# A change to a kernel

A Trainium2 kernel in Tile for eight cores. Each change is traced through the code before it is run; then its result is given, and at the end why.

## The inputs

From the reference program:

~~~python
kernel_name = 'mk_metaformer_d1_conv_nchw96_cbf418'
~~~

The reference program's inputs, by name, type and shape, before any split over the cores:

~~~text
x: bfloat16 [4, 96, 256, 256]
L0_conv_Wv: bfloat16 [96, 96]
L0_conv_bv: bfloat16 [96]
L0_conv_Wqk: bfloat16 [192, 96]
L0_conv_bqk: bfloat16 [192]
L0_conv_Wm1: bfloat16 [2, 256]
L0_conv_bm1: bfloat16 [256]
L0_conv_Wm2: bfloat16 [256, 3]
L0_conv_bm2: bfloat16 [3]
L0_conv_Wdw: bfloat16 [96, 1, 5, 5]
L0_conv_bdw: bfloat16 [96]
L0_conv_Wp: bfloat16 [96, 96]
L0_conv_bp: bfloat16 [96]
L0_ffn_W1: bfloat16 [384, 96]
L0_ffn_b1: bfloat16 [384]
L0_ffn_W2: bfloat16 [96, 384]
L0_ffn_b2: bfloat16 [96]
~~~

## The kernel

This version passes the check below. Parts that the changes do not touch are left out, as marked.

~~~python
import numpy as np
import concourse.bass as bass
from concourse import mybir
from concourse.replica_groups import get_cc_xor_peer_info
BF = mybir.dt.bfloat16
F16 = mybir.dt.float16
F32 = mybir.dt.float32
I16 = mybir.dt.int16
ALU = mybir.AluOpType
ACT = mybir.ActivationFunctionType
AX = mybir.AxisListType
C = 96
HID = 384
NB = 16
T = 2048
SCALE = 32.0 ** -0.5
CHUNKS = [(s,) for s in range(16)]
EARLY = {"x", "sqa", "rb", "vc", "q", "k", "vt", "P", "am", "av", "ar", "at", "rf", "rbf", "Rb"}
MAGIC = 1.5 * 2.0 ** 31
def input_shard_spec():
    return {"x": (("core_a", "core_b"), None, None, None)}
def _consts():
# ... lines 23 to 25 left out
    rel = np.stack([np.repeat(v, 15), np.tile(v, 15)]).astype(np.float32)
# ... lines 27 to 38 left out
def kernel(tc, ins, outs):
# ... lines 40 to 53 left out
    with es:
        cp = es.enter_context(tc.tile_pool(name="consts", bufs=1))
        pp = es.enter_context(tc.tile_pool(name="psum", bufs=1, space=bass.MemoryType.PSUM))
        dp = es.enter_context(tc.tile_pool(name="dram", bufs=1, space=bass.MemoryType.DRAM))
        def W(shape, dt, tag, bufs=1):
            return (wpb if tag in EARLY else pools["late"]).tile(shape, dt, name=tag, tag=tag, bufs=bufs)
        def PS(tag="mm", bufs=3, shape=(128, 512), dt=F32):
            return pp.tile(list(shape), dt, name=tag, tag=tag, bufs=bufs)
        ident = cp.tile([128, 128], BF, name="ident")
        idf16 = cp.tile([128, 128], F16, name="idf16")
        sel = cp.tile([128, 16, 32], BF, name="sel")
        flag = cp.tile([128, 1], F32, name="flag")
        nflag = cp.tile([128, 1], F32, name="nflag")
        ones = cp.tile([128, 1], BF, name="ones")
        pools = {}
        wpb = es.enter_context(tc.tile_pool(name="early", bufs=1))
        def load_rows(dst, i0, n):
            xi = x[0]
            if i0 + n <= 126:
                nc.sync.dma_start(dst, xi[:, bass.ds(hh * 128 + (2 + i0), n), :])
            elif i0 >= 126:
                nc.sync.dma_start(dst, xi[:, bass.ds(hh * (-128) + (128 + i0 - 126), n), :])
            else:
                k = 126 - i0
                load_rows(dst[:, 0:k], i0, k)
                load_rows(dst[:, k:n], 126, n - k)
# ... lines 80 to 83 left out
        stage_pool = tc.tile_pool(name="stage", bufs=1)
        sp = stage_pool.__enter__()
        idst = sp.tile([128, 128], F32, name="idst")
# ... lines 87 to 93 left out
        for nm, key, bkey, r0 in (("q", "L0_conv_Wqk", "L0_conv_bqk", 0), ("k", "L0_conv_Wqk", "L0_conv_bqk", 96), ("v", "L0_conv_Wv", "L0_conv_bv", 0)):
            raw = sp.tile([C, C], BF, name="raw" + nm)
            nc.sync.dma_start(raw[:], ins[key][r0:r0 + C, :])
            s = sp.tile([C, 1], F32, name="rs" + nm)
            nc.vector.tensor_reduce(s[:], raw[:], AX.X, ALU.add)
            nc.vector.tensor_scalar(s[:], s[:], -1.0 / C, None, op0=ALU.mult)
            cen = sp.tile([C, C], F16, name="cen" + nm)
# ... lines 101 to 103 left out
            w = cp.tile([128, C], F16, name="wT" + nm)
            nc.vector.memset(w[C:128, :], 0.0)
            nc.vector.tensor_copy(w[:C, :], ps[:])
            br = sp.tile([C + 1, C], BF, name="br" + nm)
# ... lines 108 to 110 left out
        rawp = sp.tile([C, C], BF, name="rawp")
# ... lines 112 to 114 left out
        wpT = cp.tile([128, C], BF, name="wpT")
        nc.vector.memset(wpT[C:128, :], 0.0)
        nc.vector.tensor_copy(wpT[:C, :], ps[:])
        bdw = sp.tile([C, 1], BF, name="bdw")
        nc.sync.dma_start(bdw[:], ins["L0_conv_bdw"][:].rearrange("(o a) -> o a", a=1))
        bpr = sp.tile([C, 1], BF, name="bpr")
# ... lines 121 to 123 left out
        cvec = cp.tile([C, 1], F32, name="cvec")
        nc.vector.tensor_tensor(cvec[:], ps[:], bpr[:], op=ALU.add)
        def q_mul_tile(dst_f16, src):
            nc.vector.tensor_copy(dst_f16, src)
            nc.vector.tensor_scalar(dst_f16.bitcast(I16), dst_f16.bitcast(I16), MAGIC, MAGIC, op0=ALU.add, op1=ALU.subtract)
        w1T = cp.tile([128, HID], F16, name="w1T")
        nc.vector.memset(w1T[C:128, :], 0.0)
        w2T = cp.tile([128, 3, C], F16, name="w2T")
        for i in range(3):
            r = sp.tile([128, C], BF, name="w1r%d" % i)
            nc.sync.dma_start(r[:], ins["L0_ffn_W1"][i * 128:(i + 1) * 128, :])
            rq = sp.tile([128, C], F16, name="w1q%d" % i)
# ... lines 136 to 139 left out
        r = sp.tile([C, HID], BF, name="w2r")
        nc.sync.dma_start(r[:], ins["L0_ffn_W2"][:, :])
        rq = sp.tile([C, HID], F16, name="w2q")
# ... lines 143 to 147 left out
        b1 = cp.tile([128, 3], F32, name="b1")
        b2 = cp.tile([C, 1], F32, name="b2")
        b1r = sp.tile([128, 3], BF, name="b1r")
        nc.sync.dma_start(b1r[:], ins["L0_ffn_b1"][:].rearrange("(i p) -> p i", p=128))
        b1h = sp.tile([128, 4], F16, name="b1h")
        nc.vector.tensor_copy(b1h[:, 0:3], b1r[:])
        b2r = sp.tile([C, 1], BF, name="b2r")
# ... lines 155 to 160 left out
        relt = sp.tile([2, 225], F32, name="relt")
        nc.sync.dma_start(relt[:], d_rel[:, :])
        wm1r = sp.tile([2, 256], BF, name="wm1r")
        nc.sync.dma_start(wm1r[:], ins["L0_conv_Wm1"][:, :])
        wm1 = sp.tile([2, 256], F32, name="wm1")
        nc.vector.tensor_copy(wm1[:], wm1r[:])
        bm1r = sp.tile([128, 2], BF, name="bm1r")
        nc.sync.dma_start(bm1r[:], ins["L0_conv_bm1"][:].rearrange("(i p) -> p i", p=128))
        bm1 = sp.tile([128, 2], F32, name="bm1")
        nc.vector.tensor_copy(bm1[:], bm1r[:])
        wm2r = sp.tile([128, 2, 3], BF, name="wm2r")
        nc.sync.dma_start(wm2r[:], ins["L0_conv_Wm2"][:, :].rearrange("(i p) h -> p i h", p=128))
        wm2 = sp.tile([128, 2, 3], F16, name="wm2")
        nc.vector.tensor_copy(wm2[:], wm2r[:])
        bm2r = sp.tile([128, 3], BF, name="bm2r")
        nc.sync.dma_start(bm2r[:], ins["L0_conv_bm2"][:].partition_broadcast(128))
        hid = sp.tile([128, 2, 15, 15], F32, name="hid")
        for i in range(2):
            ps = PS(shape=(128, 225))
            nc.tensor.matmul(ps[:], wm1[:, i * 128:(i + 1) * 128], relt[:], start=True, stop=True)
            nc.scalar.activation(hid[:, i].rearrange("p a b -> p (a b)"), ps[:], ACT.Relu, bias=bm1[:, i:i + 1])
        h8 = sp.tile([128, 2, 2, 8, 15, 8], F16, name="h8")
        for b0 in range(8):
            nc.vector.tensor_copy(h8[:, 0, :, b0], hid[:, :, :, b0:b0 + 8])
            nc.vector.tensor_tensor(h8[:, 1, :, b0], hid[:, :, :, b0:b0 + 8], h8[:, 0, :, b0], op=ALU.subtract)
        mc = sp.tile([128, 64], F32, name="mc")
        mr_ = sp.tile([128, 64], F32, name="mr_")
        nc.sync.dma_start(mc[:], d_samec[:, :])
        nc.sync.dma_start(mr_[:], d_diffr[:, :])
        BT = cp.tile([128, 4, 3, 64], F16, name="BT")
        def bias_table():
            psb = PS(shape=(64, 64, 3))
            for n in range(64):
                ny, nx = n // 8, n % 8
                for i in range(4):
                    nc.tensor.matmul(psb[:, n, :], h8[:, i // 2, i % 2, 7 - nx, 7 - ny:15 - ny, :].rearrange("p a b -> p (a b)"), wm2[:, i % 2, :], start=(i == 0), stop=(i == 3))
            bsum = sp.tile([128, 64, 3], F32, name="bsum")
            nc.vector.tensor_tensor(bsum[:64], psb[:], bm2r[:64].unsqueeze(1).to_broadcast([64, 64, 3]), op=ALU.add)
            psb = PS(shape=(128, 64, 3))
            nc.tensor.matmul(psb[64:128].rearrange("p n h -> p (n h)"), idst[:64, :64], bsum[:64].rearrange("p n h -> p (n h)"), start=True, stop=True)
            nc.vector.tensor_copy(bsum[64:128], psb[64:128])
            bh = sp.tile([128, 3, 64], F32, name="bh")
            bt3 = sp.tile([128, 3, 64], F32, name="bt3")
            rowf = sp.tile([128, 64], F32, name="rowf")
            nc.vector.tensor_scalar(rowf[:], mr_[:], flag[:, 0:1], None, op0=ALU.mult)
            nc.vector.tensor_scalar(rowf[:], rowf[:], -1.0, 1.0, op0=ALU.mult, op1=ALU.add)
            nc.vector.tensor_copy(bh[:], bsum[:].rearrange("p n h -> p h n"))
            b3 = [128, 3, 64]
            both = sp.tile([128, 64], F32, name="both")
            nc.vector.tensor_tensor(both[:], mc[:], rowf[:], op=ALU.mult)
            nc.vector.tensor_scalar(BT[:, 0], bh[:], 1.0 / SCALE, None, op0=ALU.mult)
            nc.vector.tensor_tensor(both[:], both[:], rowf[:], op=ALU.subtract)
            nc.vector.tensor_scalar(both[:], both[:], 100.0 / SCALE, None, op0=ALU.mult)
            nc.vector.tensor_scalar(mc[:], mc[:], 100.0 / SCALE, -100.0 / SCALE, op0=ALU.mult, op1=ALU.add)
            nc.vector.tensor_scalar(rowf[:], rowf[:], 100.0, -100.0, op0=ALU.mult, op1=ALU.add)
            nc.vector.tensor_tensor(bt3[:], bh[:], rowf[:].unsqueeze(1).to_broadcast(b3), op=ALU.add)
            nc.vector.tensor_scalar(BT[:, 2], bt3[:], 1.0 / SCALE, None, op0=ALU.mult)
            nc.vector.tensor_copy(BT[:, 1], mc[:].unsqueeze(1).to_broadcast(b3))
            nc.vector.tensor_copy(BT[:, 3], both[:].unsqueeze(1).to_broadcast(b3))
        sels = sp.tile([128, 16, 32], F32, name="sels")
        nc.sync.dma_start(sels[:].rearrange("p a b -> p (a b)"), d_sel[:, :])
        nc.vector.tensor_copy(sel[:], sels[:])
        wdr = sp.tile([C, 5, 5], BF, name="wdr")
        nc.sync.dma_start(wdr[:].rearrange("c a b -> c (a b)"), ins["L0_conv_Wdw"][:, 0, :, :].rearrange("c a b -> c (a b)"))
        Z = [dp.tile([C, 6, 20, 16, 2], BF, name="Zd%d" % i) for i in range(2)]
        def put_z(i, w):
            wi = sp.tile([C, 6, 20, 16, 2], BF, name="wi%d" % i)
            for pq in range(2):
                nc.vector.tensor_copy(wi[:, :, :, :, pq], w[:, pq:pq + 6])
            nc.sync.dma_start(Z[i][:].rearrange("c d r s q -> c (d r s q)"), wi[:].rearrange("c d r s q -> c (d r s q)"))
        wz = sp.tile([C, 7, 20, 16], BF, name="wz")
# ... lines 232 to 239 left out
        CW = cp.tile([128, 3, 32, 128], BF, name="CWt")
        def load_cw(zt, r0, r1, g0=0, g1=32):
            for c_ in range(3):
                for par in range(2):
                    p0 = c_ * 40 + par
                    for t in range(3):
                        d = 3 - 2 * (t - 1) - par
                        m0 = c_ * 32
                        src = zt[:, d, r0:r1].rearrange("(g c) r s q -> c r g (s q)", c=3)[c_]
                        nc.sync.dma_start(CW[p0 + 2 * r0:p0 + 2 * r1 - 1:2, t, g0:g1, m0:m0 + 32], src[:, g0:g1])
        def late_taps():
            wl = sp.tile([C, 7, 20, 16], BF, name="wl")
            nc.vector.tensor_copy(wl[:].rearrange("c d r s -> c (d r s)"), wz[:].rearrange("c d r s -> c (d r s)"))
            for (r, s) in ((14, 10), (14, 11), (15, 11), (12, 12), (13, 12), (13, 13)):
                nc.vector.tensor_scalar(wl[:, :, r, s], wl[:, :, r, s], nflag[:C, 0:1], None, op0=ALU.mult)
            wfl = sp.tile([C, 5, 5], F32, name="wfl")
            nc.vector.tensor_scalar(wfl[:], wdr[:], flag[:C, 0:1], None, op0=ALU.mult)
            for (r, s, dy) in ((12, 10, 4), (11, 11, 4), (12, 11, 3), (15, 12, 1), (16, 12, 0), (15, 13, 0)):
                for dx in range(5):
                    d = 5 - dx
                    nc.vector.tensor_tensor(wl[:, d, r, s:s + 1], wl[:, d, r, s:s + 1], wfl[:, dy, dx:dx + 1], op=ALU.add)
            put_z(1, wl)
            stage_pool.__exit__(None, None, None)
            pools["late"] = es.enter_context(tc.tile_pool(name="late", bufs=1, reuse_waits="tile"))
        Vd = dp.tile([C, 132, 2, 130], BF, name="Vd")
        CVd = [dp.tile([C, 16, 2, 128], BF, name="CVd%d" % u) for u in range(8)]
        r1d = [dp.tile([16, 128], F16, name="r1d%d" % s) for s in range(17)]
        r2d = [dp.tile([16, 128], F16, name="r2d%d" % s) for s in range(16)]
        Rd = [dp.tile([C, 64], BF, name="Rd%d" % s) for s in range(16)]
        chunk_of = {b: c for c, bs in enumerate(CHUNKS) for b in bs}
        mine = [nc.dram_tensor("mine%d" % c, [C, len(bs) * T], BF) for c, bs in enumerate(CHUNKS)]
        every = [nc.dram_tensor("every%d" % c, [8, C, len(bs) * T], BF) for c, bs in enumerate(CHUNKS)]
        mhalf = cp.tile([128, 16], F32, name="mhalf")
        nc.vector.memset(mhalf[:], -0.5)
        xs_t = [cp.tile([128, T], F16, name="xs%d" % i) for i in range(2)]
        ao_t = [cp.tile([128, 8, 256], BF, name="ao%d" % i) for i in range(5)]
        cv_t = [cp.tile([128, 8, 2, 128], BF, name="cv%d" % i) for i in range(1)]
        xe = cp.tile([128, 1024], F16, name="xe")
        tt_t = [cp.tile([128, T], F16, name="tt%d" % i) for i in range(2)]
        ci_t = cp.tile([128, 32, 130], BF, name="ci")
        for t_ in xs_t + [xe]:
            nc.gpsimd.memset(t_[C:128, :].bitcast(F32), 0.0)
            nc.gpsimd.memset(t_[C:C + 1, :], 1.0)
        def clear_pads():
            nc.gpsimd.memset(CW[:].rearrange("p a b c -> p (a b c)").bitcast(F32), 0.0)
            nc.gpsimd.memset(ci_t[96:128].rearrange("p a b -> p (a b)").bitcast(F32), 0.0)
            for t_ in ao_t:
                nc.gpsimd.memset(t_[C:128].rearrange("p a b -> p (a b)").bitcast(F32), 0.0)
            for t_ in cv_t:
                nc.gpsimd.memset(t_[C:128].rearrange("p a b c -> p (a b c)").bitcast(F32), 0.0)
            for t_ in tt_t:
                nc.gpsimd.memset(t_[C:128, :].bitcast(F32), 0.0)
        cen = cp.tile([C, C], F16, name="cen")
        nc.vector.tensor_scalar(cen[:], idf16[:C, :C], 1.0 / C, None, op0=ALU.subtract)
        def evac(e, o, i):
            if e == "v":
                nc.vector.tensor_copy(o, i)
            else:
                nc.scalar.activation(o, i, ACT.Copy)
        class Stats:
            def __init__(self, xt, sq, nch, eps, dtile, tag):
                self.__dict__.update(xt=xt, sq=sq, nch=nch, eps=eps, dt=dtile, tag=tag)
            def mm(self):
                self.st = st = PS(shape=(128, 2, self.nch))
                for c in range(self.nch):
                    sl = slice(c * 128, (c + 1) * 128)
                    nc.tensor.matmul(st[:, 0, c:c + 1], self.xt[:, sl], ones[:C, :], start=True, stop=True)
                    nc.tensor.matmul(st[:, 1, c:c + 1], self.sq[:, sl], ones[:C, :], start=True, stop=True)
            def small(self):
                nch, tag, st = self.nch, self.tag, self.st
                m = W([128, 16], F32, tag + "m", 2)
                v = W([128, 16], F32, tag + "v", 2)
                self.rr = rr = W([128, 32], F16, tag + "r", 2)
                nc.vector.tensor_scalar(m[:, :nch], st[:, 0, :], 1.0 / C, None, op0=ALU.mult)
                nc.vector.tensor_tensor(v[:, :nch], m[:, :nch], m[:, :nch], op=ALU.mult)
                nc.vector.scalar_tensor_tensor(v[:, :nch], st[:, 1, :], 1.0 / C, v[:, :nch], op0=ALU.mult, op1=ALU.subtract)
                nc.vector.tensor_scalar(v[:, :nch], v[:, :nch], 0.0, self.eps, op0=ALU.max, op1=ALU.add)
                nc.gpsimd.tensor_tensor(rr[:, :nch], v[:, :nch], mhalf[:, :nch], op=ALU.pow)
            def fin(self):
                k = self.nch
                tp = PS(shape=(32, 128), dt=F16)
                nc.tensor.transpose(tp[:k, :], self.rr[:, :k], idf16[:])
                ts = W([32, 128], F16, self.tag + "t", 2)
                nc.vector.tensor_copy(ts[:k, :], tp[:k, :])
                nc.sync.dma_start(self.dt[0:k, :], ts[:k, :])
        def vtile():
            vc = W([C, 2216], BF, "vc", 1)
            def view(o):
                return vc[:, o:o + 2080].rearrange("c (r q i) -> c r q i", q=2, i=130)
            return vc, view
        def v_store(vc, view, n, dst_rows):
            nc.gpsimd.tensor_copy(view(0)[:, :n, :, 1:3], view(129)[:, :n, :, 0:2])
            v = view(0)
            nc.gpsimd.tensor_copy(v[:, :n, 0, 0:1], v[:, :n, 0, 2:3])
            nc.gpsimd.tensor_copy(v[:, :n, 1, 0:1], v[:, :n, 1, 1:2])
            nc.gpsimd.tensor_copy(v[:, :n, 0, 129:130], v[:, :n, 0, 128:129])
            nc.gpsimd.tensor_copy(v[:, :n, 1, 129:130], v[:, :n, 1, 127:128])
            for (i0, k0, m) in dst_rows:
                nc.gpsimd.dma_start(Vd[:, i0:i0 + m].rearrange("c r q i -> c (r q i)"), vc[:, k0 * 260:(k0 + m) * 260])
        class Ln1:
            def __init__(self, loads, nrows, dtile, xs):
                self.n = nrows * 256
                self.dt, self.xs, self.nrows = dtile, xs, nrows
                if loads[0][1] - 2 in (0, 8):
                    self.xt = first_x[(loads[0][1] - 2) // 8]
                    return
                self.xt = W([C, T], BF, "x", 3)
                xv = self.xt[:, :self.n].rearrange("c (r w) -> c r w", w=256)
                for (k, i0, m) in loads:
                    load_rows(xv[:, k:k + m], i0, m)
            def square(self):
                sq = W([C, T], BF, "sqa", 1)
                nc.gpsimd.tensor_tensor(sq[:, :self.n], self.xt[:, :self.n], self.xt[:, :self.n], op=ALU.mult)
                self.st = Stats(self.xt, sq, self.n // 128, 1e-6, self.dt, "a")
            def fin(self):
                self.st.fin()
                self.rb = rb = W([C, T], F16, "rb", 2)
                nch = self.n // 128
                nc.sync.dma_start(rb[:, :self.n], self.dt[0:nch, :].rearrange("a b -> (a b)").partition_broadcast(C))
            def apply(self):
                n = self.n
                x3 = self.xt[:, :n].rearrange("c (r w) -> c r w", w=256)
                r3 = self.rb[:, :n].rearrange("c (r w) -> c r w", w=256)
                o3 = self.xs[:C, :n].rearrange("c (w r x) -> c r w x", w=32, x=8)
                def win(a):
                    return a[:, :, 4:252].rearrange("c r (w x) -> c r w x", x=8)
                nc.vector.tensor_tensor(o3[:, :, 0:31, :], win(x3), win(r3), op=ALU.mult)
                nc.vector.tensor_tensor(o3[:, :, 31, 0:4], x3[:, :, 252:256], r3[:, :, 252:256], op=ALU.mult)
                nc.vector.tensor_tensor(o3[:, :, 31, 4:8], x3[:, :, 0:4], r3[:, :, 0:4], op=ALU.mult)
        class Edge(Ln1):
            def __init__(self):
                Ln1.__init__(self, ((0, 0, 2), (2, 130, 2)), 4, r1d[16], xe)
            def v(self):
                vc, view = vtile()
                for k in range(2):
                    ps = PS(shape=(C, 512))
                    nc.tensor.matmul(ps[:].rearrange("c (r w x) -> c r w x", r=2, x=8), wT["v"][:], self.xs[:, 0:1024].rearrange("c (w r x) -> c r w x", w=32, x=8)[:, 2 * k:2 * k + 2], start=True, stop=True)
                    evac("a", view(3)[:, 2 * k:2 * k + 2, :, 0:128].rearrange("c r q i -> c r i q"), ps[:].rearrange("c (r i q) -> c r i q", r=2, q=2))
                v_store(vc, view, 4, ((0, 0, 2), (130, 2, 2)))
        class Band(Ln1):
            def __init__(self, s):
                self.s = s
                self.qkt = [None, None]
                Ln1.__init__(self, ((0, 2 + 8 * s, 8),), 8, r1d[s], xs_t[s % 2])
            def qk(self, hf):
                qk = self.qkt[hf] = {}
                for nm in ("q", "k"):
                    t_ = W([C, 1024], BF, nm, 2)
                    for e in range(2):
                        ps = PS(shape=(C, 512))
                        nc.tensor.matmul(ps[:], wT[nm][:], self.xs[:, hf * 1024 + e * 512:hf * 1024 + (e + 1) * 512], start=True, stop=True)
                        evac("a", t_[:, e * 512:(e + 1) * 512], ps[:])
                        yield
                    qk[nm] = t_
            def vpoly(self):
                xw = self.xs[:].rearrange("c (w r x) -> c r w x", w=32, x=8)
                vc, view = vtile()
                for k in range(4):
                    ps = PS(shape=(C, 512))
                    nc.tensor.matmul(ps[:].rearrange("c (r w x) -> c r w x", r=2, x=8), wT["v"][:], xw[:, 2 * k:2 * k + 2], start=True, stop=True)
                    evac("a", view(3)[:, 2 * k:2 * k + 2, :, 0:128].rearrange("c r q i -> c r i q"), ps[:].rearrange("c (r i q) -> c r i q", r=2, q=2))
                    yield
                v_store(vc, view, 8, ((2 + 8 * self.s, 0, 8),))
            def vtok(self):
                self.vt = vt = W([128, 16, C], BF, "vt", 2)
                for j0 in range(0, 16, 5):
                    nj = min(5, 16 - j0)
                    ps = PS(shape=(128, 5, C))
                    for j in range(nj):
                        nc.tensor.matmul(ps[:, j, :], self.xs[:, (j0 + j) * 128:(j0 + j + 1) * 128], wT["v"][:], start=True, stop=True)
                    evac("v", vt[:, j0:j0 + nj, :], ps[:, :nj, :])
                    yield
            def scores(self, hf):
                if hf == 0:
                    self.P = W([128, 3, 16, 64], BF, "P", 2)
                P, qk = self.P, self.qkt[hf]
                sps = [PS("s", 3, shape=(128, 8, 64)) for _ in range(3)]
                e0 = 2 if self.s == NB - 1 else 0
                for h in range(3):
                    nc.tensor.matmul(sps[h][:], idf16[:], BT[:, e0, h, :].unsqueeze(1).to_broadcast([128, 8, 64]), start=True, stop=False, skip_group_check=True)
                    if hf == 1:
                        nc.tensor.matmul(sps[h][:, 7], idf16[:], BT[:, e0 + 1, h, :], start=False, stop=False, skip_group_check=True)
                yield
                for j in range(8):
                    if j == 4:
                        yield
                    for w2 in range(2):
                        c0 = (2 * j + w2) * 64
                        for h in range(3):
                            nc.tensor.matmul(sps[h][w2 * 64:(w2 + 1) * 64, j, :], qk["k"][32 * h:32 * h + 32, c0:c0 + 64],
                                             qk["q"][32 * h:32 * h + 32, c0:c0 + 64], start=False, stop=True, skip_group_check=True)
                for h in range(3):
                    nc.scalar.activation(P[:, h, hf * 8:hf * 8 + 8, :], sps[h][:], ACT.Exp, scale=SCALE)
                yield
            def sums(self):
                P, s = self.P, self.s
                Rp = PS("pv", 2, shape=(C, 64))
                for j in range(16):
                    for h in range(3):
                        nc.tensor.matmul(Rp[32 * h:32 * h + 32, :], sel[:, j, :], P[:, h, j, :], start=(j == 0), stop=(j == 15), tile_position=(0, 32 * h))
                rf = W([C, 64], F32, "rf", 2)
                nc.vector.reciprocal(rf[:], Rp[:])
                rbf = W([C, 64], BF, "rbf", 2)
                nc.vector.tensor_copy(rbf[:], rf[:])
                nc.sync.dma_start(Rd[s][:, :], rbf[:])
                self.Rb = Rb = W([C, 32, 64], BF, "Rb", 2)
                nc.sync.dma_start(Rb[:].rearrange("p a b -> p (a b)"), Rd[s][:, :].rearrange("(h w) n -> h (w n)", h=3).unsqueeze(1).to_broadcast([3, 32, T]))
            def pv(self, hf):
                P, vt, Rb = self.P, self.vt, self.Rb
                self.ao = ao_t[self.s % 5]
                ao = self.ao[:C]
                for _ in range(1):
# ... lines 452 to 461 left out
                    for w2 in range(2):
                        x0 = hf * 128 + w2 * 8 + 4
                        nj = 7 if (hf == 1 and w2 == 1) else 8
                        rb = Rb[:].rearrange("c (a t) n -> c a t n", t=2)[:, hf * 8:hf * 8 + 8, w2, :]
                        uu = u[w2][:]
                        uv = uu.rearrange("c j (r x) -> c j r x", x=8)
                        rv = rb.rearrange("c j (r x) -> c j r x", x=8)
                        ap0 = ao[:, :, x0:x0 + 8]
                        oap = bass.AP(ap0.tensor, ap0.offset, [list(ap0.ap[0]), [16, nj], list(ap0.ap[1]), list(ap0.ap[2])])
                        nc.vector.tensor_tensor(oap, uv[:, 0:nj], rv[:, 0:nj], op=ALU.mult)
                        if nj == 7:
                            u7 = uu[:, 7, :].rearrange("c (r x) -> c r x", x=8)
                            r7 = rb[:, 7, :].rearrange("c (r x) -> c r x", x=8)
                            nc.vector.tensor_tensor(ao[:, :, 252:256], u7[:, :, 0:4], r7[:, :, 0:4], op=ALU.mult)
                            nc.vector.tensor_tensor(ao[:, :, 0:4], u7[:, :, 4:8], r7[:, :, 4:8], op=ALU.mult)
            def proj_load(self):
                s = self.s
                self.cv = cv_t[0]
                cv = self.cv[:C]
                u, r0 = s // 2, (s % 2) * 8
                nc.sync.dma_start(cv.rearrange("c r q i -> c (r q i)"), CVd[u][:, r0:r0 + 8].rearrange("c r q i -> c (r q i)"))
            def res_load(self):
                s = self.s
                self.xr = xr = W([C, T], BF, "xr", 1)
                load_rows(xr[:].rearrange("c (r w) -> c r w", w=256), 2 + 8 * s, 8)
            def proj(self):
                ao, cv, xr = self.ao, self.cv, self.xr
                self.x1 = x1 = W([C, T], F16, "x1", 3)
                for k in range(4):
                    ps = PS(shape=(C, 512))
                    nc.tensor.matmul(ps[:], wpT[:], ao[:, 2 * k:2 * k + 2, :].rearrange("c r w -> c (r w)"), start=True, stop=False)
                    nc.tensor.matmul(ps[:].rearrange("c (r i q) -> c r i q", r=2, q=2), wpT[:], cv[:, 2 * k:2 * k + 2].rearrange("c r q i -> c r i q"), start=False, stop=True)
                    sl = slice(k * 512, (k + 1) * 512)
                    nc.vector.scalar_tensor_tensor(x1[:, sl], ps[:], cvec[:, 0:1], xr[:, sl], op0=ALU.add, op1=ALU.add)
                    yield
                sq = W([C, T], BF, "sqb", 1)
                nc.gpsimd.tensor_tensor(sq[:], x1[:], x1[:], op=ALU.mult)
                self.st2 = Stats(x1, sq, 16, 1e-5, r2d[self.s], "b")
            def fin2(self):
                self.st2.fin()
                self.rm = rm = W([C, T], F16, "rm", 2)
                nc.sync.dma_start(rm[:], r2d[self.s][:, :].rearrange("a b -> (a b)").partition_broadcast(C))
            def ln2(self):
                x1, rm = self.x1, self.rm
                self.tt = tt_t[self.s % 2]
                tt = self.tt[:C]
                for k in range(4):
                    sl = slice(k * 512, (k + 1) * 512)
                    ps = PS(shape=(C, 512))
                    nc.tensor.matmul(ps[:], cen[:], x1[:, sl], start=True, stop=True)
                    nc.vector.tensor_tensor(tt[:, sl], ps[:], rm[:, sl], op=ALU.mult)
                    yield
                nc.vector.tensor_scalar(tt.bitcast(I16), tt.bitcast(I16), MAGIC, MAGIC, op0=ALU.add, op1=ALU.subtract)
                self.y = [None, None]
            def ffn1(self, k):
                self.y[k] = y = W([128, 3, 1024], F16, "y", 2)
                for i in range(3):
                    for e in range(2):
                        sl = slice(k * 1024 + e * 512, k * 1024 + (e + 1) * 512)
                        ps = PS(shape=(128, 512))
                        nc.tensor.matmul(ps[:], w1T[:, i * 128:(i + 1) * 128], self.tt[:, sl], start=True, stop=True)
                        evac("a", y[:, i, e * 512:(e + 1) * 512], ps[:])
                        yield
                    nc.vector.tensor_scalar(y[:, i], y[:, i], b1[:, i:i + 1], 0.0, op0=ALU.add, op1=ALU.max)
                    nc.vector.tensor_scalar(y[:, i].bitcast(I16), y[:, i].bitcast(I16), MAGIC, MAGIC, op0=ALU.add, op1=ALU.subtract)
            def ffn2(self, k):
                if k == 0:
                    self.z = W([C, T], F16, "z", 1)
                y, z, x1 = self.y[k], self.z, self.x1
                for e in range(2):
                    ps = PS(shape=(C, 512))
                    for i in range(3):
                        nc.tensor.matmul(ps[:], w2T[:, i, :], y[:, i, e * 512:(e + 1) * 512], start=(i == 0), stop=(i == 2))
                    evac("a", z[:, k * 1024 + e * 512:k * 1024 + (e + 1) * 512], ps[:])
                    yield
                if k == 1:
                    nc.vector.tensor_scalar(z[:], z[:], b2[:, 0:1], None, op0=ALU.add)
                    ob = x1[:].bitcast(BF)
                    nc.gpsimd.tensor_tensor(ob, x1[:], z[:], op=ALU.add)
                    c = chunk_of[self.s]
                    o = self.s - CHUNKS[c][0]
                    nc.gpsimd.dma_start(mine[c][:, o * T:(o + 1) * T], ob)
                    nc.gpsimd.dma_start(out[0, :, 4 + 8 * self.s:12 + 8 * self.s, :].rearrange("c r w -> c (r w)"), ob)
        cvs = {}
        def conv_load(u):
            for c_ in range(3):
                src = Vd[:, 16 * u:16 * u + 20].rearrange("(g c) r q i -> c (r q) g i", c=3)[c_]
                nc.sync.dma_start(ci_t[c_ * 40:c_ * 40 + 40, :, :], src)
        def conv(u, g0, g1):
            if g0 == 0:
                cvs[u] = W([C, 32, 128], BF, "co", 1)
            co = cvs[u]
            for g4 in range(g0, g1):
                ps = PS(shape=(128, 4, 128))
                for gg in range(4):
                    g = g4 * 4 + gg
                    for t in range(3):
                        nc.tensor.matmul(ps[:, gg, :], CW[:, t, g, :], ci_t[:, g, t:t + 128], start=(t == 0), stop=(t == 2))
                    if gg == 1:
                        yield
                evac("a", co[:, g4 * 4:g4 * 4 + 4, :], ps[:C])
                yield
            if g1 == 8:
                for c_ in range(3):
                    dst = CVd[u][:].rearrange("(g c) r q i -> c (r q) g i", c=3)[c_]
                    nc.sync.dma_start(dst, co[c_ * 32:c_ * 32 + 32, :, :])
        bands = {}
        def B(s):
            return bands.get(s)
        def run(*gens):
            gens = [g for g in gens if g is not None]
            while gens:
                for g in list(gens):
                    try:
                        next(g)
                    except StopIteration:
                        gens.remove(g)
        def step(t):
            b1_, b2_ = B(t + 1), B(t + 2)
            b0, bp, bf = B(t), B(t - 4), B(t - 5)
            u, odd = (t - 2) // 2, t % 2
            cg = 4 * odd
            def cv(k):
                return conv(u, cg + k, cg + k + 1) if 0 <= u < 8 else None
            def of(b, f, *a):
                return getattr(b, f)(*a) if b else None
            if 0 <= t + 3 < NB and not B(t + 3):
                bands[t + 3] = Band(t + 3)
            run(of(b1_, "qk", 0), cv(0))
            hook(t, 0)
            run(of(b1_, "vpoly"), of(bp, "proj"))
            nb = B(t - 3)
            if nb:
                nb.res_load()
            if b2_:
                b2_.st.mm()
            run(of(b1_, "scores", 0), of(bf, "ln2"))
            if b2_:
                b2_.st.small()
            hook(t, 1)
            run(of(b1_, "qk", 1), of(b1_, "vtok"), cv(1))
            if b2_:
                b2_.fin()
            run(of(bf, "ffn1", 0), cv(2), cv(3))
            if odd and 0 <= u + 1 < 8:
                conv_load(u + 1)
            if u == 6:
                load_cw(Z[1], 11, 17, 16 * odd, 16 * odd + 16)
            if bp:
                bp.st2.mm()
            hook(t, 2)
            run(of(b1_, "scores", 1), of(b0, "pv", 0))
            if bp:
                bp.st2.small()
            run(of(bf, "ffn1", 1), of(b0, "pv", 1))
            if B(t + 3):
                B(t + 3).square()
            hook(t, 3)
            run(of(bf, "ffn2", 0))
            if nb:
                nb.proj_load()
            if bp:
                bp.fin2()
            if b1_:
                b1_.sums()
            run(of(bf, "ffn2", 1))
            if b2_:
                b2_.apply()
        def store(c, r):
            n, r0 = len(CHUNKS[c]) * 8, 132 * (r % 2) + 4 * (1 - r % 2) + 8 * CHUNKS[c][0]
            m = min(n, 256 - r0)
            for (a, k0, k1) in ((r0, 0, m), (0, m, n)):
                if k1 > k0:
                    nc.gpsimd.dma_start(out[r // 2, :, a:a + k1 - k0, :].rearrange("c r w -> c (r w)"), every[c][r][:, k0 * 256:k1 * 256])
        def comm(send, recv, piece):
            if send is None and recv is None:
                return
            for arm in tc.SwitchCoreId([mybir.EngineType.Pool], n=128):
                r = arm.logical % 8
                if r == 0:
                    if recv is None:
                        cc.wait_entry_barrier(synchronizes=[every[send][:, :, :]])
                        continue
                    if piece == 0:
                        cc.wait_inc(cc.sems[recv], 80, acquire=[every[recv][:, :, :]])
                    for r_ in range(2 * piece, 2 * piece + 2):
                        if r_:
                            store(recv, r_)
                elif send is not None:
                    p = get_cc_xor_peer_info(arm.logical, r)
                    cc.remote_dma(every[send][r], mine[send][:, :], remote_sem=cc.sems[send], pid=p.peer_pid,
                                  routing_id=p.peer_routing_id, dma_engine_mask=p.peer_dma_mask)
        def hook(t, piece):
            c = t - 6
            send = c if piece == 0 and 0 <= c < NB else None
            recv = c - 1 if 0 <= c - 1 < NB else None
            comm(send, recv, piece)
        with tc.collective(replica_groups=[list(range(8))], sems=len(CHUNKS), shared_outs=[e[:, :, :] for e in every]) as cc:
            with tc.manual_schedule(engines={mybir.EngineType.PE, mybir.EngineType.Activation, mybir.EngineType.DVE, mybir.EngineType.Pool, mybir.EngineType.SP}):
                for t in range(-3, NB + 5):
                    step(t)
                    if t == -3:
                        bands[1] = Band(1)
                    if t == -2:
                        bias_table()
                        ed = Edge()
                        clear_pads()
                        load_cw(Z[0], 0, 20)
                        ed.square()
                    if t == -1:
                        ed.st.mm()
                        ed.st.small()
                        ed.fin()
                    if t == 0:
                        ed.apply()
                        ed.v()
                        late_taps()
                for t in (NB + 5, NB + 6):
                    for k in range(4):
                        hook(t, k)
~~~

## The check

Each version is built for the chip and then run in the instruction-level simulator with its race detector on. The run must end, and the outputs must be finite and agree with the reference within bounds. A version can fail by a data race, a semaphore race, a deadlock, NaN or inf, wrong values, a read of memory that it has not written, or a refusal by the build. The simulator fills memory that was never written with NaN and refuses most reads of bytes that still belong to an earlier tile. Tile gives a tile its slot at its first write; tiles of one tag take their slots in the order in which the code first writes them, while other ready work may be reordered; a deadlock over slots is found when the kernel is built.

## Change 1, to the kernel above

~~~diff
--- before.py
+++ after.py
@@ -187,7 +187,7 @@
         mr_ = sp.tile([128, 64], F32, name="mr_")
         nc.sync.dma_start(mc[:], d_samec[:, :])
         nc.sync.dma_start(mr_[:], d_diffr[:, :])
-        BT = cp.tile([128, 4, 3, 64], F16, name="BT")
+        EB = cp.tile([128, 4, 3, 64], BF, name="EB")
         def bias_table():
             psb = PS(shape=(64, 64, 3))
             for n in range(64):
@@ -208,15 +208,11 @@
             b3 = [128, 3, 64]
             both = sp.tile([128, 64], F32, name="both")
             nc.vector.tensor_tensor(both[:], mc[:], rowf[:], op=ALU.mult)
-            nc.vector.tensor_scalar(BT[:, 0], bh[:], 1.0 / SCALE, None, op0=ALU.mult)
-            nc.vector.tensor_tensor(both[:], both[:], rowf[:], op=ALU.subtract)
-            nc.vector.tensor_scalar(both[:], both[:], 100.0 / SCALE, None, op0=ALU.mult)
-            nc.vector.tensor_scalar(mc[:], mc[:], 100.0 / SCALE, -100.0 / SCALE, op0=ALU.mult, op1=ALU.add)
-            nc.vector.tensor_scalar(rowf[:], rowf[:], 100.0, -100.0, op0=ALU.mult, op1=ALU.add)
-            nc.vector.tensor_tensor(bt3[:], bh[:], rowf[:].unsqueeze(1).to_broadcast(b3), op=ALU.add)
-            nc.vector.tensor_scalar(BT[:, 2], bt3[:], 1.0 / SCALE, None, op0=ALU.mult)
-            nc.vector.tensor_copy(BT[:, 1], mc[:].unsqueeze(1).to_broadcast(b3))
-            nc.vector.tensor_copy(BT[:, 3], both[:].unsqueeze(1).to_broadcast(b3))
+            nc.scalar.activation(EB[:, 0].rearrange("p h n -> p (h n)"), bh[:].rearrange("p h n -> p (h n)"), ACT.Exp)
+            for i, m_ in ((1, mc), (2, rowf), (3, both)):
+                nc.vector.tensor_scalar(m_[:], m_[:], 100.0, -100.0, op0=ALU.mult, op1=ALU.add)
+                nc.vector.tensor_tensor(bt3[:], bh[:], m_[:].unsqueeze(1).to_broadcast(b3), op=ALU.add)
+                nc.scalar.activation(EB[:, i].rearrange("p h n -> p (h n)"), bt3[:].rearrange("p h n -> p (h n)"), ACT.Exp)
         sels = sp.tile([128, 16, 32], F32, name="sels")
         nc.sync.dma_start(sels[:].rearrange("p a b -> p (a b)"), d_sel[:, :])
         nc.vector.tensor_copy(sel[:], sels[:])
@@ -266,15 +262,13 @@
         r1d = [dp.tile([16, 128], F16, name="r1d%d" % s) for s in range(17)]
         r2d = [dp.tile([16, 128], F16, name="r2d%d" % s) for s in range(16)]
         Rd = [dp.tile([C, 64], BF, name="Rd%d" % s) for s in range(16)]
-        chunk_of = {b: c for c, bs in enumerate(CHUNKS) for b in bs}
-        mine = [nc.dram_tensor("mine%d" % c, [C, len(bs) * T], BF) for c, bs in enumerate(CHUNKS)]
         every = [nc.dram_tensor("every%d" % c, [8, C, len(bs) * T], BF) for c, bs in enumerate(CHUNKS)]
         mhalf = cp.tile([128, 16], F32, name="mhalf")
         nc.vector.memset(mhalf[:], -0.5)
         xs_t = [cp.tile([128, T], F16, name="xs%d" % i) for i in range(2)]
         ao_t = [cp.tile([128, 8, 256], BF, name="ao%d" % i) for i in range(5)]
-        cv_t = [cp.tile([128, 8, 2, 128], BF, name="cv%d" % i) for i in range(1)]
-        xe = cp.tile([128, 1024], F16, name="xe")
+        cv_t = [cp.tile([128, 8, 2, 128], BF, name="cv%d" % i) for i in range(2)]
+        xe = sp.tile([128, 1024], F16, name="xe")
         tt_t = [cp.tile([128, T], F16, name="tt%d" % i) for i in range(2)]
         ci_t = cp.tile([128, 32, 130], BF, name="ci")
         for t_ in xs_t + [xe]:
@@ -353,7 +347,7 @@
                 self.st = Stats(self.xt, sq, self.n // 128, 1e-6, self.dt, "a")
             def fin(self):
                 self.st.fin()
-                self.rb = rb = W([C, T], F16, "rb", 2)
+                self.rb = rb = W([C, T], F16, "rb", 1)
                 nch = self.n // 128
                 nc.sync.dma_start(rb[:, :self.n], self.dt[0:nch, :].rearrange("a b -> (a b)").partition_broadcast(C))
             def apply(self):
@@ -414,12 +408,6 @@
                     self.P = W([128, 3, 16, 64], BF, "P", 2)
                 P, qk = self.P, self.qkt[hf]
                 sps = [PS("s", 3, shape=(128, 8, 64)) for _ in range(3)]
-                e0 = 2 if self.s == NB - 1 else 0
-                for h in range(3):
-                    nc.tensor.matmul(sps[h][:], idf16[:], BT[:, e0, h, :].unsqueeze(1).to_broadcast([128, 8, 64]), start=True, stop=False, skip_group_check=True)
-                    if hf == 1:
-                        nc.tensor.matmul(sps[h][:, 7], idf16[:], BT[:, e0 + 1, h, :], start=False, stop=False, skip_group_check=True)
-                yield
                 for j in range(8):
                     if j == 4:
                         yield
@@ -427,9 +415,16 @@
                         c0 = (2 * j + w2) * 64
                         for h in range(3):
                             nc.tensor.matmul(sps[h][w2 * 64:(w2 + 1) * 64, j, :], qk["k"][32 * h:32 * h + 32, c0:c0 + 64],
-                                             qk["q"][32 * h:32 * h + 32, c0:c0 + 64], start=False, stop=True, skip_group_check=True)
+                                             qk["q"][32 * h:32 * h + 32, c0:c0 + 64], start=True, stop=True)
                 for h in range(3):
                     nc.scalar.activation(P[:, h, hf * 8:hf * 8 + 8, :], sps[h][:], ACT.Exp, scale=SCALE)
+                    e0 = 2 if self.s == NB - 1 else 0
+                    nj = 8 if hf == 0 else 7
+                    p1 = P[:, h, hf * 8:hf * 8 + nj, :]
+                    nc.vector.tensor_tensor(p1, p1, EB[:, e0, h, :].unsqueeze(1).to_broadcast([128, nj, 64]), op=ALU.mult)
+                    if hf == 1:
+                        p2 = P[:, h, 15, :]
+                        nc.vector.tensor_tensor(p2, p2, EB[:, e0 + 1, h, :], op=ALU.mult)
                 yield
             def sums(self):
                 P, s = self.P, self.s
@@ -476,17 +471,17 @@
                             nc.vector.tensor_tensor(ao[:, :, 0:4], u7[:, :, 4:8], r7[:, :, 4:8], op=ALU.mult)
             def proj_load(self):
                 s = self.s
-                self.cv = cv_t[0]
+                self.cv = cv_t[self.s % 2]
                 cv = self.cv[:C]
                 u, r0 = s // 2, (s % 2) * 8
                 nc.sync.dma_start(cv.rearrange("c r q i -> c (r q i)"), CVd[u][:, r0:r0 + 8].rearrange("c r q i -> c (r q i)"))
             def res_load(self):
                 s = self.s
-                self.xr = xr = W([C, T], BF, "xr", 1)
+                self.xr = xr = W([C, T], BF, "xr", 2)
                 load_rows(xr[:].rearrange("c (r w) -> c r w", w=256), 2 + 8 * s, 8)
             def proj(self):
                 ao, cv, xr = self.ao, self.cv, self.xr
-                self.x1 = x1 = W([C, T], F16, "x1", 3)
+                self.x1 = x1 = W([C, T], F16, "x1", 4)
                 for k in range(4):
                     ps = PS(shape=(C, 512))
                     nc.tensor.matmul(ps[:], wpT[:], ao[:, 2 * k:2 * k + 2, :].rearrange("c r w -> c (r w)"), start=True, stop=False)
@@ -494,7 +489,7 @@
                     sl = slice(k * 512, (k + 1) * 512)
                     nc.vector.scalar_tensor_tensor(x1[:, sl], ps[:], cvec[:, 0:1], xr[:, sl], op0=ALU.add, op1=ALU.add)
                     yield
-                sq = W([C, T], BF, "sqb", 1)
+                sq = W([C, T], BF, "sqb", 2)
                 nc.gpsimd.tensor_tensor(sq[:], x1[:], x1[:], op=ALU.mult)
                 self.st2 = Stats(x1, sq, 16, 1e-5, r2d[self.s], "b")
             def fin2(self):
@@ -538,9 +533,6 @@
                     nc.vector.tensor_scalar(z[:], z[:], b2[:, 0:1], None, op0=ALU.add)
                     ob = x1[:].bitcast(BF)
                     nc.gpsimd.tensor_tensor(ob, x1[:], z[:], op=ALU.add)
-                    c = chunk_of[self.s]
-                    o = self.s - CHUNKS[c][0]
-                    nc.gpsimd.dma_start(mine[c][:, o * T:(o + 1) * T], ob)
                     nc.gpsimd.dma_start(out[0, :, 4 + 8 * self.s:12 + 8 * self.s, :].rearrange("c r w -> c (r w)"), ob)
         cvs = {}
         def conv_load(u):
@@ -576,89 +568,113 @@
                         next(g)
                     except StopIteration:
                         gens.remove(g)
+        def proj_step(p):
+            return 16 if p in (12, 13) else 17 if p > 13 else p + 4
+        def ffn_step(p):
+            return proj_step(p) + 1
+        def conv_parts(t):
+            if t == 16:
+                return [(7, 0, 8)]
+            u, odd = (t - 2) // 2, t % 2
+            return [(u, 4 * odd, 4 * odd + 4)] if 0 <= u < 7 else []
         def step(t):
-            b1_, b2_ = B(t + 1), B(t + 2)
-            b0, bp, bf = B(t), B(t - 4), B(t - 5)
-            u, odd = (t - 2) // 2, t % 2
-            cg = 4 * odd
+            b0, b1_, b2_ = B(t), B(t + 1), B(t + 2)
+            bps = [bands[p] for p in range(NB) if proj_step(p) == t]
+            bfs = [bands[p] for p in range(NB) if ffn_step(p) == t]
+            more, bfs = bfs[1:], bfs[:1]
+            nbs = [bands[p] for p in range(NB) if proj_step(p) == t + 1]
+            pieces = [(u, g, g + 1) for (u, g0, g1) in conv_parts(t) for g in range(g0, g1)]
+            per = len(pieces) // 4
             def cv(k):
-                return conv(u, cg + k, cg + k + 1) if 0 <= u < 8 else None
+                return seq(*[conv(*a) for a in pieces[per * k:per * (k + 1)]])
+            def seq(*gens):
+                for g in gens:
+                    if g is not None:
+                        yield from g
             def of(b, f, *a):
                 return getattr(b, f)(*a) if b else None
+            def each(bs, f, *a):
+                return seq(*[getattr(b, f)(*a) for b in bs])
             if 0 <= t + 3 < NB and not B(t + 3):
                 bands[t + 3] = Band(t + 3)
+            if b2_:
+                b2_.st.mm()
+                b2_.st.small()
             run(of(b1_, "qk", 0), cv(0))
             hook(t, 0)
-            run(of(b1_, "vpoly"), of(bp, "proj"))
-            nb = B(t - 3)
-            if nb:
-                nb.res_load()
+            run(of(b1_, "vpoly"), each(bps, "proj"))
+            for b in nbs:
+                b.res_load()
             if b2_:
-                b2_.st.mm()
-            run(of(b1_, "scores", 0), of(bf, "ln2"))
-            if b2_:
-                b2_.st.small()
+                b2_.fin()
+            run(of(b1_, "scores", 0), each(bfs, "ln2"))
             hook(t, 1)
             run(of(b1_, "qk", 1), of(b1_, "vtok"), cv(1))
-            if b2_:
-                b2_.fin()
-            run(of(bf, "ffn1", 0), cv(2), cv(3))
-            if odd and 0 <= u + 1 < 8:
-                conv_load(u + 1)
-            if u == 6:
-                load_cw(Z[1], 11, 17, 16 * odd, 16 * odd + 16)
-            if bp:
-                bp.st2.mm()
+            run(each(bfs, "ffn1", 0), seq(cv(2), cv(3)))
+            if t % 2 and 0 <= t - 1 <= 14:
+                conv_load((t - 1) // 2)
+            if t in (14, 15):
+                load_cw(Z[1], 11, 17, 16 * (t % 2), 16 * (t % 2) + 16)
+            for b in bps:
+                b.st2.mm()
             hook(t, 2)
             run(of(b1_, "scores", 1), of(b0, "pv", 0))
-            if bp:
-                bp.st2.small()
-            run(of(bf, "ffn1", 1), of(b0, "pv", 1))
+            for b in bps:
+                b.st2.small()
+            if b2_:
+                b2_.apply()
+            run(each(bfs, "ffn1", 1), of(b0, "pv", 1))
             if B(t + 3):
                 B(t + 3).square()
             hook(t, 3)
-            run(of(bf, "ffn2", 0))
-            if nb:
-                nb.proj_load()
-            if bp:
-                bp.fin2()
+            run(each(bfs, "ffn2", 0))
+            for b in nbs:
+                b.proj_load()
             if b1_:
                 b1_.sums()
-            run(of(bf, "ffn2", 1))
-            if b2_:
-                b2_.apply()
+            run(each(bfs, "ffn2", 1))
+            for b in more:
+                run(b.ln2())
+                run(b.ffn1(0))
+                run(b.ffn1(1))
+                run(b.ffn2(0))
+                run(b.ffn2(1))
+            for b in bps:
+                b.fin2()
         def store(c, r):
             n, r0 = len(CHUNKS[c]) * 8, 132 * (r % 2) + 4 * (1 - r % 2) + 8 * CHUNKS[c][0]
             m = min(n, 256 - r0)
             for (a, k0, k1) in ((r0, 0, m), (0, m, n)):
                 if k1 > k0:
                     nc.gpsimd.dma_start(out[r // 2, :, a:a + k1 - k0, :].rearrange("c r w -> c (r w)"), every[c][r][:, k0 * 256:k1 * 256])
-        def comm(send, recv, piece):
-            if send is None and recv is None:
+        entered = []
+        def comm(sends, recvs, piece):
+            if not sends and not recvs:
                 return
             for arm in tc.SwitchCoreId([mybir.EngineType.Pool], n=128):
                 r = arm.logical % 8
                 if r == 0:
-                    if recv is None:
-                        cc.wait_entry_barrier(synchronizes=[every[send][:, :, :]])
-                        continue
-                    if piece == 0:
-                        cc.wait_inc(cc.sems[recv], 80, acquire=[every[recv][:, :, :]])
-                    for r_ in range(2 * piece, 2 * piece + 2):
-                        if r_:
-                            store(recv, r_)
-                elif send is not None:
-                    p = get_cc_xor_peer_info(arm.logical, r)
-                    cc.remote_dma(every[send][r], mine[send][:, :], remote_sem=cc.sems[send], pid=p.peer_pid,
-                                  routing_id=p.peer_routing_id, dma_engine_mask=p.peer_dma_mask)
+                    if not entered:
+                        cc.wait_entry_barrier(synchronizes=[every[0][:, :, :]])
+                    for c in recvs:
+                        if piece == 0:
+                            cc.wait_inc(cc.sems[c], 80, acquire=[every[c][:, :, :]])
+                        for r_ in range(2 * piece, 2 * piece + 2):
+                            if r_:
+                                store(c, r_)
+                for c in sends:
+                    if r:
+                        p = get_cc_xor_peer_info(arm.logical, r)
+                        cc.remote_dma(every[c][r], bands[c].x1[:].bitcast(BF), remote_sem=cc.sems[c], pid=p.peer_pid,
+                                      routing_id=p.peer_routing_id, dma_engine_mask=p.peer_dma_mask)
+            entered.append(1)
         def hook(t, piece):
-            c = t - 6
-            send = c if piece == 0 and 0 <= c < NB else None
-            recv = c - 1 if 0 <= c - 1 < NB else None
-            comm(send, recv, piece)
+            sends = [p for p in range(NB) if ffn_step(p) + 1 == t] if piece == 0 else []
+            recvs = [p for p in range(NB) if ffn_step(p) + 2 == t]
+            comm(sends, recvs, piece)
         with tc.collective(replica_groups=[list(range(8))], sems=len(CHUNKS), shared_outs=[e[:, :, :] for e in every]) as cc:
             with tc.manual_schedule(engines={mybir.EngineType.PE, mybir.EngineType.Activation, mybir.EngineType.DVE, mybir.EngineType.Pool, mybir.EngineType.SP}):
-                for t in range(-3, NB + 5):
+                for t in range(-3, NB + 3):
                     step(t)
                     if t == -3:
                         bands[1] = Band(1)
@@ -676,6 +692,6 @@
                         ed.apply()
                         ed.v()
                         late_taps()
-                for t in (NB + 5, NB + 6):
+                for t in (NB + 3, NB + 4):
                     for k in range(4):
                         hook(t, k)
~~~

### Trace

1. Hunks in order.
 - `BT` (F16) becomes `EB` (BF), same shape, in `cp`; the table now holds exp(bias) and exp(bias+mask), written by ScalarE.
 - `mine` and `chunk_of` go; `cv_t` gets two tiles; `xe` moves from `cp` to `sp`.
 - Tag `rb` goes from 2 slots to 1.
 - `scores` loses the bias matmuls, uses `start=True, stop=True`, and multiplies `P` by `EB` on VectorE.
 - `cv_t[self.s % 2]`; `xr` 2 slots, `x1` 4, `sqb` 2.
 - The store to `mine` goes.
 - `proj_step`, `ffn_step`, `conv_parts` and a reordered `step`.
 - `comm` sends from `x1` in SBUF; `entered` guards the entry barrier; `hook` uses lists; the loops become `range(-3, NB + 3)` and `(NB + 3, NB + 4)`.

2. `EB`. Row 0 is exp(bh). Rows 1 to 3 turn a 0/1 mask into 0/-100, add `bh`, and take Exp. `both` is mc*rowf, formed before the in-place loop changes `mc` and `rowf`, so its value is right. Each `bt3` rewrite follows an Exp that reads it; Tile tracks that. Writers precede `scores`: `bias_table()` runs after `step(-2)`, and the first `scores` is in `step(-1)` with b1_=B(0). exp(s+b)=exp(s)exp(b), with masked entries near zero, so the algebra holds.

3. `scores` PSUM. Does `start=True` per 64x64 block damage neighbours? It clears has_written bits of the bank and written quadrants, not data. Each block is one matmul with K=32, nothing accumulates afterward, so cleared bits lose nothing. The three heads have separate "s" tiles. With w2=0/1 the outputs lie on different quadrants. The multiplies `p1`, `p2` touch SBUF only; hf=0 covers j 0..7, hf=1 covers 8..14, then 15. Coverage is complete.

4. `xe` in `sp`. Writers are the memsets and `ed.apply()`, the reader is `ed.v()`; both calls precede `late_taps()`, which executes `stage_pool.__exit__`. No later call names `xe`. Closed by that order.

5. `rb` with one slot. Is there ever a second `rb` alive? `Edge` subclasses `Ln1` and defines only `__init__` and `v`, so `ed.fin()` is `Ln1.fin` and allocates tag `rb` too, from `wpb`.
 First trips by hand:
 - t=-2: b2_=B(0). `b2_.fin()` writes rb(0), `b2_.apply()` reads it in the same step.
 - t=-1: b2_=B(1). `fin()` writes rb(1), `apply()` reads it inside `step(-1)`. After the step, `if t == -1:` runs `ed.st.mm()`, `ed.st.small()`, `ed.fin()`: the DMA into rb(ed) takes the sole slot once B(1).apply has read.
 - t=0: `step(0)` comes first, b2_=B(2). `b2_.fin()` does `W([C, T], F16, "rb", 1)` and then `nc.sync.dma_start(rb[:, :self.n], ...)`, whose first write needs the slot. The holder is rb(ed), and its readers are the three multiplies of `ed.apply()`, called under `if t == 0:` after `step(0)`.

6. Can `ed.apply()` get ahead? The whole loop is inside `tc.manual_schedule(engines={... DVE ... SP})`, which names VectorE, so its stream should keep code order; VectorE's queue is strict FIFO by the Trainium skill. Inside `step(0)`, `b2_.apply()` issues `nc.vector.tensor_tensor(o3..., win(r3))` on rb(2). That precedes `ed.apply()` on VectorE. The chain: `ed.apply()` waits behind B(2).apply on VectorE; B(2).apply waits for the rb(2) DMA; that DMA waits for the release of rb(ed), which requires `ed.apply()`. This is a cycle. Previously two slots held rb(ed) and rb(2) together; nothing replaces the second one. Slots go in code order of first writes, so rb(2) cannot go before rb(ed) either, and even that would leave the DVE order to satisfy differently.

7. Does any skip break it? `bands[2]` exists: `step(-1)` creates `Band(t + 3)` = Band(2). Only bands 0 and 1 take preloaded `first_x`, and that return skips only the x load. `b2_` is therefore true at t=0, and `ed` is made at t=-2 unconditionally. The cycle is reached on every core.

8. Remaining places. `x1`: at t=16 bands 12 and 13 take slots of 8 and 9, sent at hooks 14 and 15; at t=17 bands 14 and 15 take those of 10 and 11, sent at hooks (16,0) and (17,0), before `proj`. Four slots suffice.
 `xr`: two loads at t=15 after the proj of t=15, and two at t=16 after the proj of t=16; the count fits two. `cv_t` alternates in the same way.

9. `ao_t`: pv of band 15 writes index 0 at t=15; band 10 was read at t=14. Bands 11 to 15 use five different indices, so the changed proj steps of the last bands are harmless.

10. Convolution. t=2..15 do u=0..6 in halves; t=16 does u=7 with eight pieces, two per `cv`. `conv_load(7)` is at t=15 after the last pieces of u=6. The store to CVd[7] is queued in step 16 before `proj_load` of 14 and 15. `load_cw` at 14 and 15 follows the halves it replaces. Closed.

11. `comm`. The first send is t=6 (ffn_step(0)=5), with `entered` empty, so rank 0 waits for the barrier; the append occurs after the arms. Last sends are at t=19 for 14 and 15, receives at t=20=NB+4, within the closing loop. The bitcast `x1` source is SBUF, written by the Pool add a step earlier. `store` still uses `CHUNKS`; `chunk_of` has no remaining use.

12. Weighing. Steps 5 to 7 give a slot cycle on `rb` at t=0, fixed by code order and independent of timing; the slot allocator meets it while the kernel is built, ahead of any simulated value. Nothing else printed fails. The forecast is a deadlock over the `rb` slot, found at build.

Verdict before the run: it deadlocks (chance of passing: 4 in 100).

### Result

The version deadlocked.

~~~text
concourse.bass_interp.DeadlockException: Deadlock detected!
Tile rb_1194 (needed by I-1195, InstDMACopy from kernel.py::352) is waiting for a slot of tag 'rb' (without tag= or offset=, a tile's tag is its name) of pool 'early' (bufs=1); all of that tag's slots are held by rb_1111.
Tile pv_1464 (needed by I-1465, InstMatmult from kernel.py::434) is waiting for a slot of tag 'pv' (without tag= or offset=, a tile's tag is its name) of pool 'psum' (bufs=2); all of that tag's slots are held by pv_1408, pv_1409.
If the tiles on a line above must be live at the same time, raise bufs= for their tag or give some of them another tag.
Core 0, ins I-1405, InstTensorTensor from kernel.py::360 deadlocked waiting for instruction I-1195, InstDMACopy from kernel.py::352 to complete in instruction I-1405
Core 0, ins I-1406, InstTensorTensor from kernel.py::361 deadlocked waiting for instruction I-1195, InstDMACopy from kernel.py::352 to complete in instruction I-1406
Core 0, ins I-1406, InstTensorTensor from kernel.py::361 deadlocked waiting for instruction I-1405, InstTensorTensor from kernel.py::360 to start in instruction I-1406
Core 0, ins I-1407, InstTensorTensor from kernel.py::362 deadlocked waiting for instruction I-1195, InstDMACopy from kernel.py::352 to complete in instruction I-1407
Core 0, ins I-1407, InstTensorTensor from kernel.py::362 deadlocked waiting for instruction I-1406, InstTensorTensor from kernel.py::361 to start in instruction I-1407
Core 0, ins I-1458, InstTensorTensor from kernel.py::466 deadlocked waiting for instruction I-1407, InstTensorTensor from kernel.py::362 to start in instruction I-1458
Core 0, ins I-1459, InstTensorTensor from kernel.py::466 deadlocked waiting for instruction I-1458, InstTensorTensor from kernel.py::466 to start in instruction I-1459
Core 0, ins I-1460, InstTensorTensor from kernel.py::470 deadlocked waiting for instruction I-1459, InstTensorTensor from kernel.py::466 to start in instruction I-1460
[cut]
~~~

## Trying a fix

Steps 5 to 7 found this. `rb_1194`, needed by I-1195 at line 352, is the load for B(2); `rb_1111` is the Edge's. I-1405 to I-1407 at lines 360 to 362 are B(2)'s multiplies, ahead of `ed.apply()` on VectorE. The `pv` lines follow from that stall. The message is cut.

~~~diff
--- before.py
+++ after.py
@@ -689,6 +689,6 @@
                         ed.st.small()
                         ed.fin()
+                        ed.apply()
                     if t == 0:
-                        ed.apply()
                         ed.v()
                         late_taps()
~~~

The three reads of the Edge's `rb` now precede `step(0)` on VectorE, so its one slot is free for B(2); `xe` is still written before `ed.v()` and before the stage pool closes. No tile is added, whereas a second `rb` slot would cost 4 KiB per partition in a nearly full SBUF. The remaining risk is a later fault that the deadlock hid, chiefly in the remote sends straight from `x1` and the doubled last bands. Chance of passing: 82 in 100.

The patched version passed the check.

The run confirms that reading the Edge's `rb` before `step(0)` cures the fault; the patched version was not run on a chip. The single slot and the rest of the change stay. What goes is the overlap of the Edge's `rb` load with the VectorE work of `step(0)`. That SBUF is "nearly full" was neither printed nor tested.

## Why change 1 failed

The deciding rule is the check's own statement: tiles of one tag take their slots in the code order of their first writes. A tile keeps its slot until its last reader is done, and `tc.manual_schedule` names DVE, so that reader cannot pass earlier VectorE code. Before the change, the second slot of `rb` let both tiles be live at once during `step(0)`.

On a chip. The build stops while the instructions are being ordered, so no program exists and nothing reaches a chip.

The trace in hindsight. The forecast was right. Steps 5 and 6 decided it, with the inherited `fin`, the holder and the VectorE order, and both hold.

Step 6's "even that would leave the DVE order to satisfy differently" is loose and carries no weight.

To carry over. When a tag's slot count is cut, list every caller of the allocating method, inherited ones included, and check that, on an engine kept in code order, each tile's last reader is issued before the first instruction that needs the tile next in its slot.
